# A change to a kernel

A Trainium2 kernel in Tile for eight cores. Each change is traced through the code before it is run; then its result is given, and at the end why.

## The inputs

From the reference program:

~~~python
kernel_name = 'mk_macaron_d1_jaxref_r8_aba1bb'
~~~

The reference program's inputs, by name, type and shape, before any split over the cores:

~~~text
L0_attn_x: bfloat16 [16, 256, 128]
L0_attn_w_q: bfloat16 [16, 128, 64]
L0_attn_w_k: bfloat16 [16, 128, 64]
L0_attn_w_v: bfloat16 [16, 128, 64]
L0_attn_w_o: bfloat16 [1024, 128]
L0_ffn_gate_weight: bfloat16 [8, 128]
L0_ffn_ln_gamma: bfloat16 [128]
L0_ffn_ln_beta: bfloat16 [128]
L0_ffn_wi: bfloat16 [8, 128, 512]
L0_ffn_wo: bfloat16 [8, 512, 128]
L0_ffn_conf_w1: bfloat16 [64, 128]
L0_ffn_conf_b1: bfloat16 [64]
L0_ffn_conf_w2: bfloat16 [1, 64]
L0_ffn_conf_b2: bfloat16 [1]
L0_ffn_comp_w: bfloat16 [1, 128]
L0_ffn_comp_b: bfloat16 [1]
~~~

## The kernel

This version passes the check below.

~~~python
import concourse.bass as bass
import concourse.tile as tile
from concourse import mybir
from concourse.libnrt import get_dma_mask_from_physical, logical_to_physical_core_id
from concourse.masks import make_identity
F32 = mybir.dt.float32
BF = mybir.dt.bfloat16
F16 = mybir.dt.float16
ALU = mybir.AluOpType
ACTF = mybir.ActivationFunctionType
AX = mybir.AxisListType
EPS = 1e-5
NE = 8
CAP = 256
NSLOT = 1024
LIM = 128
BIG = 16384.0
RLO, RHI = 1e-30, 1e30
I32 = mybir.dt.int32
ALL = [list(range(8))]
def input_shard_spec():
    return {"L0_attn_x": (("core_a", "core_b", "hbm"), None, None)}
def kernel(tc, ins, outs):
    nc = tc.nc
    ins = {k: v[tuple(slice(None) for _ in v.shape)] for k, v in ins.items()}
    outs = [o[tuple(slice(None) for _ in o.shape)] for o in outs]
    V, S, T, G = nc.vector, nc.scalar, nc.tensor, nc.gpsimd
    with (
        tc.sbuf_pool(name="cst", bufs=1) as cst,
        tc.sbuf_pool(name="wk", bufs=1) as wk,
        tc.sbuf_pool(name="rot", bufs=2) as rot,
        tc.psum_pool(name="pa", bufs=2) as pa,
        tc.psum_pool(name="pb", bufs=4) as pb,
        tc.manual_schedule(engines={mybir.EngineType.PE, mybir.EngineType.Activation, mybir.EngineType.DVE}),
    ):
        def psA(dtype=F32, w=1024):
            return pa.tile([128, w], dtype, name="psA", tag="psA")
        def psB(dtype=F32, w=512):
            return pb.tile([128, w], dtype, name="psB", tag="psB")
        X = wk.tile([128, 4, 128], BF, name="X")
        gw = cst.tile([10, 128], BF, name="gw")
        nc.sync.dma_start(out=X[:].rearrange("p (b r) h -> p b r h", b=2),
                          in_=ins["L0_attn_x"].rearrange("b (p r) h -> p b r h", r=2))
        nc.scalar.dma_start(out=gw[0:8, :], in_=ins["L0_ffn_gate_weight"])
        nc.scalar.dma_start(out=gw[8:9, :], in_=ins["L0_ffn_ln_gamma"].rearrange("(o h) -> o h", o=1))
        nc.sync.dma_start(out=gw[9:10, :], in_=ins["L0_ffn_ln_beta"].rearrange("(o h) -> o h", o=1))
        WI = cst.tile([128, NE, 512], BF, name="WI")
        WO = cst.tile([128, NE, 4, 128], BF, name="WO")
        nc.sync.dma_start(out=WI[:], in_=ins["L0_ffn_wi"].rearrange("e h i -> h e i"))
        nc.sync.dma_start(out=WO[:], in_=ins["L0_ffn_wo"].rearrange("e (p c) h -> p e c h", c=4))
        WQ = cst.tile([128, 16, 64], BF, name="WQ")
        WK = cst.tile([128, 16, 64], BF, name="WK")
        WV = cst.tile([128, 16, 64], BF, name="WV")
        WP = cst.tile([128, 8, 128], BF, name="WP")
        WIv = WI[:].rearrange("h e (i c) -> h e i c", c=4)
        S.preload_act_table_set("natural_log_exp_and_others")
        ones = cst.tile([128, 512], BF, name="ones")
        V.memset(ones[:], 1.0)
        nlim = cst.tile([128, 1], F32, name="nlim")
        V.memset(nlim[:], -float(LIM))
        mhalf = cst.tile([128, 2], F32, name="mhalf")
        V.memset(mhalf[:], -0.5)
        pid = V.partition_id()
        idb = cst.tile([128, 128], BF, name="idb")
        make_identity(nc, idb[:])
        tie = cst.tile([128, NE], F32, name="tie")
        G.iota(tie[:], pattern=[[1, NE]], base=0, channel_multiplier=0, allow_small_or_imprecise_dtypes=True)
        us = cst.tile([128, 128], BF, name="us")
        G.affine_select(out=us[:], in_=ones[:, 0:128], pattern=[[1, 128]], compare_op=ALU.is_gt, fill=0.0,
                        base=0, channel_multiplier=-1)
        ui = cst.tile([128, 128], BF, name="ui")
        G.affine_select(out=ui[:], in_=ones[:, 0:128], pattern=[[1, 128]], compare_op=ALU.is_ge, fill=0.0,
                        base=0, channel_multiplier=-1)
        usb = cst.tile([128, 128], BF, name="usb")
        G.affine_select(out=usb[:], in_=us[:], pattern=[[1, 128]], compare_op=ALU.not_equal, fill=-BIG,
                        base=0, channel_multiplier=-1)
        bigc = cst.tile([128, 16], BF, name="bigc")
        G.memset(bigc[:], BIG / 128)
        ec = cst.tile([128, 2, 8], BF, name="ec")
        G.iota(ec[:], pattern=[[0, 2], [1, 8]], base=0, channel_multiplier=0, allow_small_or_imprecise_dtypes=True)
        class Moe:
            pass
        def warm(n, w=512):
            p = psB()
            for _ in range(n):
                T.matmul(p[:, 0:w], ones[:, 0:128], ones[:, 0:w], start=True, stop=True)
        def m_new(x, nm):
            M = Moe()
            M.x, M.nm = x, nm
            for f in ("st", "mv", "r", "nb", "xn", "xnT", "mx", "oh", "d", "rk", "slot", "base", "pl", "pr", "cnt", "rx", "pd"):
                setattr(M, f, {})
            M.rkt = wk.tile([128, 4, 8], F32, name=nm + "rkt")
            M.gkt = wk.tile([128, 4], F32, name=nm + "gkt")
            M.dt = wk.tile([128, 4, 8], F32, name=nm + "dt")
            return M
        def tl(M, f, b, shape, dt=F32):
            if b in getattr(M, f):
                return getattr(M, f)[b]
            t = wk.tile(shape, dt, name=f"{M.nm}{f}{b}")
            getattr(M, f)[b] = t
            return t
        def m_stat(M, b, i):
            if i == 0:
                tl(M, "st", b, [128, 2, 6])
                tl(M, "mv", b, [128, 2, 2])
            V.bn_stats(out=M.st[b][:, i, :], in_=M.x[b][:, i, :])
            if i == 1:
                for k in range(2):
                    V.bn_aggr(out=M.mv[b][:, k, :], in_=M.st[b][:, k, :])
        def rsqrt(out, v, eps, nm):
            a = wk.tile([128, 2], F32, name=nm)
            G.tensor_scalar(out=a[:], in0=v, scalar1=eps, scalar2=None, op0=ALU.add)
            G.tensor_tensor(out=out, in0=a[:], in1=mhalf[:], op=ALU.pow)
        def m_rs(M, b, two=True):
            rx = tl(M, "rx", b, [128, 2])
            rsqrt(rx[:], M.mv[b][:, :, 1], EPS * EPS / (1.0 + EPS) if two else EPS, f"{M.nm}a{b}")
            if not two:
                M.r[b] = rx
        def m_r1(M, b):
            rsqrt(tl(M, "r", b, [128, 2])[:], M.mv[b][:, :, 1], EPS, f"{M.nm}a1{b}")
        def m_xn(M, b, engines):
            r, mv = M.rx[b], M.mv[b]
            xn = tl(M, "xn", b, [128, 2, 128], BF)
            if "S" in engines:
                nb = tl(M, "nb", b, [128, 2])
                V.scalar_tensor_tensor(out=nb[:], in0=mv[:, :, 0], scalar=-1.0, in1=r[:], op0=ALU.mult,
                                       op1=ALU.mult)
            for i in range(2):
                if engines[i] == "S":
                    S.activation(xn[:, i, :], M.x[b][:, i, :], ACTF.Identity, scale=r[:, i:i + 1],
                                 bias=nb[:, i:i + 1])
                else:
                    (V if engines[i] == "V" else G).tensor_scalar(
                        out=xn[:, i, :], in0=M.x[b][:, i, :], scalar1=mv[:, i, 0:1], scalar2=r[:, i:i + 1],
                        op0=ALU.subtract, op1=ALU.mult)
        def m_tr(M, b):
            pt = psB(BF, 1024)
            for i in range(2):
                T.transpose(pt[:, i * 128:(i + 1) * 128], M.xn[b][:, i, :], idb[:])
            xnT = tl(M, "xnT", b, [128, 256], BF)
            V.tensor_copy(xnT[:], pt[:, 0:256])
        def mm(o, l, rr, st=False, last=False):
            T.matmul(o, l, rr, start=st, stop=last, skip_group_check=True)
        def m_logit(M, b):
            pl = M.pl[b] = psB()
            for i, g in enumerate((bh, bl)):
                mm(pl[:, 0:16], ones[:, 0:128], g[:].rearrange("p j e -> p (j e)"), st=i == 0)
            for i in range(2):
                for g in (gh, gl):
                    mm(pl[:, 8 * i:8 * i + 8], M.xnT[b][:, i * 128:(i + 1) * 128], g[:], last=g is gl)
        def b8(t2):
            return t2.unsqueeze(2).to_broadcast([128, 2, 8])
        def be(t8):
            return t8.unsqueeze(1).to_broadcast([128, 2, 8])
        def m_top(M, b):
            L = M.pl[b][:, 0:16].rearrange("p (j e) -> p j e", j=2)
            mx = tl(M, "mx", b, [128, 2])
            V.tensor_reduce(out=mx[:], in_=L, axis=AX.X, op=ALU.max)
            oh = tl(M, "oh", b, [128, 2, 8], BF)
            V.tensor_tensor(out=oh[:], in0=L, in1=b8(mx[:]), op=ALU.is_ge)
            d = M.dt[:, 2 * b:2 * b + 2, :]
            V.tensor_tensor(out=d, in0=L, in1=b8(mx[:]), op=ALU.subtract)
            S.activation(d, d, ACTF.Exp)
        def m_rank0(M, b):
            pr = M.pr[b] = psB()
            mm(pr[:, 0:16], ones[:, 0:128], bigc[:], st=True)
            mm(pr[:, 16:32].rearrange("p (j e) -> p j e", j=2), ones[:, 0:128], ec[:])
            if b == 1:
                for q in range(2):
                    mm(pr[:, 0:32].rearrange("p (g e) -> p g e", g=4), ones[:, 0:128],
                       M.oh[0][:, q, :].unsqueeze(1).to_broadcast([128, 4, 8]))
        def m_rank(M, b):
            pr = M.pr[b]
            oh = M.oh[b]
            f = oh[:].rearrange("p j e -> p (j e)")
            both = pr[:, 0:32].rearrange("p (r j e) -> p r j e", r=2, j=2)
            mm(pr[:, 0:16], usb[:], f)
            mm(pr[:, 16:32], ui[:], f)
            mm(both[:, :, 0, :], us[:], be(oh[:, 1, :]))
            mm(both[:, :, 1, :], ui[:], be(oh[:, 0, :]), last=True)
            if b == 1:
                pc = psB()
                for q in range(4):
                    mm(pc[:, 0:8], ones[:, 0:128], M.oh[q // 2][:, q % 2, :], st=q == 0, last=q == 3)
                S.copy(tl(M, "cnt", 0, [128, 8])[:], pc[:, 0:8])
                M.over = wk.tile([128, 1], F32, name=M.nm + "ov")
                S.activation(wk.tile([128, 8], F32, name=M.nm + "oj")[:], pc[:, 0:8], ACTF.Relu, bias=nlim[:],
                             accum_out=M.over[:])
        def m_slot(M, b):
            pr = M.pr[b]
            sl = wk.tile([128, 2, 8], F32, name=f"{M.nm}sl{b}")
            V.tensor_copy(M.rkt[:, 2 * b:2 * b + 2, :], pr[:, 0:16].rearrange("p (j e) -> p j e", j=2))
            V.scalar_tensor_tensor(out=sl[:], in0=M.rkt[:, 2 * b:2 * b + 2, :], scalar=float(LIM),
                                   in1=pr[:, 16:32].rearrange("p (j e) -> p j e", j=2), op0=ALU.is_lt, op1=ALU.mult)
            V.tensor_reduce(out=tl(M, "slot", b, [128, 2])[:], in_=sl[:], axis=AX.X, op=ALU.add)
        def m_base(M, b):
            hr = wk.tile([128, 2, 2], F32, name=f"{M.nm}hr{b}")
            G.tensor_scalar(out=hr[:, 0, :], in0=M.r[b][:, 0:2], scalar1=0.5, scalar2=1.0, op0=ALU.mult, op1=ALU.add)
            G.tensor_tensor(out=hr[:, 1, :], in0=M.mv[b][:, :, 0], in1=M.r[b][:, 0:2], op=ALU.mult)
            G.tensor_scalar(out=hr[:, 1, :], in0=hr[:, 1, :], scalar1=-0.5, scalar2=None, op0=ALU.mult)
            base = tl(M, "base", b, [128, 2, 128])
            for i in range(2):
                G.tensor_scalar(out=base[:, i, :], in0=M.x[b][:, i, :], scalar1=hr[:, 0, i:i + 1],
                                scalar2=hr[:, 1, i:i + 1], op0=ALU.mult, op1=ALU.add)
        def m_dsel(M, hf, j):
            V.tensor_scalar(out=M.D[:, hf, j, :], in0=iota[:, hf * 512:(hf + 1) * 512],
                            scalar1=M.slot[j // 2][:, j % 2:j % 2 + 1], scalar2=None, op0=ALU.is_equal)
        def m_disp(M, hf, j):
            if j == 0:
                M.pd[hf] = psB()
            T.matmul(M.pd[hf][:], M.xn[j // 2][:, j % 2, :], M.D[:, hf, j, :], start=j == 0, stop=j == 3)
        def second(M):
            r2 = wk.tile([128, 4, 8], F32, name="o_r2", tag="o_r2")
            for b in range(2):
                rb = r2[:, 2 * b:2 * b + 2, :]
                V.tensor_scalar(out=rb, in0=M.rkt[:, 2 * b:2 * b + 2, :], scalar1=float(LIM - 1), scalar2=0.0, op0=ALU.subtract,
                                op1=ALU.max)
                V.tensor_tensor(out=rb, in0=rb, in1=M.oh[b][:], op=ALU.mult)
            with tc.For_i(0, NE, 1) as e:
                s2 = wk.tile([128, 4], F32, name="o_s2", tag="o_s2")
                V.tensor_copy(s2[:], r2[:, :, bass.ds(e, 1)].rearrange("p j o -> p (j o)"))
                D2 = wk.tile([128, 4, 128], BF, name="o_D2", tag="o_D2")
                p2 = psB()
                c2 = psB(BF, 1024)
                for j in range(4):
                    V.tensor_scalar(out=D2[:, j, :], in0=iota[:, 0:128], scalar1=s2[:, j:j + 1], scalar2=None,
                                    op0=ALU.is_equal)
                    T.matmul(p2[:, 0:128], M.xn[j // 2][:, j % 2, :], D2[:, j, :], start=j == 0, stop=j == 3)
                for j in range(4):
                    T.transpose(c2[:, j * 128:(j + 1) * 128], D2[:, j, :], idb[:])
                C2 = wk.tile([128, 512], BF, name="o_C2", tag="o_C2")
                V.tensor_copy(C2[:], c2[:, 0:512])
                X2 = wk.tile([128, 128], BF, name="o_X2", tag="o_X2")
                V.tensor_scalar(out=X2[:], in0=p2[:, 0:128], scalar1=gam, scalar2=bet, op0=ALU.mult, op1=ALU.add)
                wi2 = wk.tile([128, 512], BF, name="o_wi", tag="o_wi")
                V.tensor_copy(wi2[:], WI[:, bass.ds(e, 1), :].rearrange("h o i -> h (o i)"))
                wo2 = wk.tile([128, 4, 128], BF, name="o_wo", tag="o_wo")
                V.tensor_copy(wo2[:], WO[:, bass.ds(e, 1), :, :].rearrange("p o c h -> p (o c) h"))
                wi2v = wi2[:].rearrange("h (i c) -> h i c", c=4)
                h2 = psA()
                for c in range(4):
                    T.matmul(h2[:, c * 128:(c + 1) * 128], wi2v[:, :, c], X2[:], start=True, stop=True)
                H2 = wk.tile([128, 4, 128], BF, name="o_H2", tag="o_H2")
                S.activation(H2[:].rearrange("p c t -> p (c t)"), h2[:, 0:512], ACTF.Gelu)
                o2 = h2[:, 512:640]
                for c in range(4):
                    T.matmul(o2, H2[:, c, :], wo2[:, c, :], start=c == 0, stop=c == 3)
                e2 = wk.tile([128, 128], BF, name="o_e2", tag="o_e2")
                V.tensor_copy(e2[:], o2)
                q2 = psA()
                for j in range(4):
                    T.matmul(q2[:, j * 128:(j + 1) * 128], C2[:, j * 128:(j + 1) * 128], e2[:], start=True, stop=True)
                for j in range(4):
                    V.scalar_tensor_tensor(out=M.base[j // 2][:, j % 2, :], in0=q2[:, j * 128:(j + 1) * 128],
                                           scalar=M.gkt[:, j:j + 1], in1=M.base[j // 2][:, j % 2, :], op0=ALU.mult, op1=ALU.add)
        def m_alloc(M):
            M.D = wk.tile([128, 2, 4, 512], BF, name="D", tag="D")
            M.XT = [wk.tile([128, w], BF, name=f"XT{i}", tag=f"XT{i}") for i, w in enumerate((256, 256, 512))]
            M.C = wk.tile([128, NE, 512], BF, name="C", tag="C")
        def m_main(M, emit, done, pre=None, last=False):
            nm = M.nm
            D, XT, C = M.D, M.XT, M.C
            cnt = M.cnt[0]
            flag = wk.tile([128, 1], I32, name=nm + "flag")
            G.tensor_scalar(out=flag[:], in0=M.over[:], scalar1=0.5, scalar2=None, op0=ALU.is_gt)
            every = wk.tile([128, 8, 8], F32, name=nm + "every")
            with tc.collective(replica_groups=ALL, shared_outs=[every[:]], sems=1) as cc:
                (rs,) = cc.sems
                cc.remote_dma_broadcast_einops(every[:], cnt[:], remote_sem=rs, repeat="R p e -> S p R e")
                cc.wait_inc(rs, 16, acquire=[every[:]])
            S.preload_act_table(ACTF.Gelu)
            s16 = wk.tile([128, 4], F16, name=nm + "s16")
            phs, eos, pos = {}, {}, {}
            sm = wk.tile([128, 4], F32, name=nm + "sm")
            off = wk.tile([128, 8], F32, name=nm + "off")
            em = wk.tile([128, 8, 8], F32, name=nm + "em")
            wt = wk.tile([128, 4], F32, name=nm + "wt")
            gr = wk.tile([128, 4, 8], F32, name=nm + "gr")
            def gates(k):
                if k == 0:
                    V.tensor_reduce(out=sm[:], in_=M.dt[:], axis=AX.X, op=ALU.add)
                    V.tensor_tensor(out=em[:], in0=every[:].rearrange("p r e -> p e r"),
                                    in1=mask[:].unsqueeze(1).to_broadcast([128, 8, 8]), op=ALU.mult)
                elif k == 1:
                    V.reciprocal(wt[:], sm[:])
                    V.tensor_reduce(out=off[:], in_=em[:], axis=AX.X, op=ALU.add)
                elif k == 2:
                    V.tensor_tensor(out=gr[:], in0=M.rkt[:], in1=off[:].unsqueeze(1).to_broadcast([128, 4, 8]),
                                    op=ALU.add)
                    V.tensor_scalar(out=gr[:], in0=gr[:], scalar1=float(CAP), scalar2=0.5, op0=ALU.is_lt, op1=ALU.mult)
                else:
                    V.tensor_reduce(out=M.gkt[:], in_=gr[:], axis=AX.X, op=ALU.add)
                    V.tensor_tensor(out=M.gkt[:], in0=M.gkt[:], in1=wt[:], op=ALU.mult)
            def ffn1(k):
                ph = phs[k] = psA()
                for a in range(2):
                    e = 2 * k + a
                    q = (e % 2 if e < 4 else e % 4) * 128
                    for c in range(4):
                        o = a * 512 + c * 128
                        T.matmul(ph[:, o:o + 128], WIv[:, e, :, c], XT[min(k, 2)][:, q:q + 128], start=True, stop=True)
            Hs = {}
            def gelu(k):
                H = Hs[k] = rot.tile([128, 2, 4, 128], BF, name="H", bufs=3)
                S.activation(H[:].rearrange("p a c t -> p (a c t)"), phs[k][:], ACTF.Gelu)
            def ffn2(k):
                po = pos[k] = psB()
                for a in range(2):
                    for c in range(4):
                        T.matmul(po[:, a * 128:(a + 1) * 128], Hs[k][:, a, c, :], WO[:, 2 * k + a, c, :],
                                 start=c == 0, stop=c == 3)
            def evac(k):
                eo = eos[k] = rot.tile([128, 256], BF, name="eo", bufs=3)
                V.tensor_copy(eo[:], pos[k][:, 0:256])
            def onehots(k):
                for e in (2 * k, 2 * k + 1):
                    V.tensor_scalar(out=C[:, e, :], in0=bc[:], scalar1=pidx[:, e:e + 1], scalar2=None, op0=ALU.is_equal)
            def disp(hf):
                for j in range(4):
                    if (hf, j) not in done:
                        m_dsel(M, hf, j)
                for j in range(4):
                    if (hf, j) not in done:
                        m_disp(M, hf, j)
            disp(0)
            more = nc.values_load(flag[0:1, 0:1], min_val=0, max_val=1)
            for k in range(2):
                S.activation(XT[k][:], M.pd[0][:, k * 256:(k + 1) * 256], ACTF.Identity, scale=gam, bias=bet)
            if pre:
                pre()
            for b in range(2):
                if b not in M.base:
                    m_base(M, b)
            with tc.If(more > 0):
                for k in range(4):
                    gates(k)
                second(M)
            disp(1)
            V.tensor_scalar(out=XT[2][:], in0=M.pd[1][:], scalar1=gam, scalar2=bet, op0=ALU.mult, op1=ALU.add)
            for b in range(2):
                S.copy(s16[:, 2 * b:2 * b + 2], M.slot[b][:])
            ffn1(0)
            gelu(0)
            pbc = psB(F16, 1024)
            for j in range(4):
                T.transpose(pbc[:, j * 128:(j + 1) * 128], s16[:, j:j + 1].to_broadcast([128, 128]), id16[:])
            bc = wk.tile([128, 512], F16, name=nm + "bc")
            V.tensor_copy(bc[:], pbc[:, 0:512])
            ffn1(1)
            gelu(1)
            onehots(0)
            onehots(1)
            ffn1(2)
            gelu(2)
            ffn2(0)
            evac(0)
            onehots(2)
            gates(0)
            pcs = [psB(), psB()]
            def comb(k):
                for j in range(4):
                    for a in range(2):
                        i = j % 2
                        T.matmul(pcs[j // 2][:, i * 128:(i + 1) * 128], C[:, 2 * k + a, j * 128:(j + 1) * 128],
                                 eos[k][:, a * 128:(a + 1) * 128], start=(k == 0 and a == 0 and i == 0),
                                 stop=(k == 3 and a == 1), skip_group_check=True)
            ffn1(3)
            gelu(3)
            ffn2(1)
            comb(0)
            evac(1)
            gates(1)
            onehots(3)
            ffn2(2)
            comb(1)
            evac(2)
            gates(2)
            ffn2(3)
            comb(2)
            evac(3)
            gates(3)
            comb(3)
            if not last:
                S.preload_act_table_set("natural_log_exp_and_others")
            for b in range(2):
                for i in range(2):
                    emit(2 * b + i, pcs[b][:, i * 128:(i + 1) * 128], M.gkt[:, 2 * b + i:2 * b + i + 1], M.base[b][:, i, :])
        M1 = m_new([X[:, 0:2, :], X[:, 2:4, :]], "m1")
        for j in range(4):
            m_stat(M1, j // 2, j % 2)
        m_rs(M1, 0)
        m_rs(M1, 1)
        pgw = psB(BF, 1024)
        T.transpose(pgw[:, 0:10], gw[:], idb[0:10, 0:10])
        gate10 = cst.tile([128, 10], F32, name="gate10")
        S.copy(gate10[:], pgw[:, 0:10])
        gate, gam, bet = gate10[:, 0:8], gate10[:, 8:9], gate10[:, 9:10]
        G.tensor_scalar(out=gam, in0=gam, scalar1=(1.0 + EPS) ** -0.5, scalar2=None, op0=ALU.mult)
        gg = cst.tile([128, 8], F32, name="gg")
        G.tensor_scalar(out=gg[:], in0=gate, scalar1=gam, scalar2=None, op0=ALU.mult)
        gh = cst.tile([128, 8], BF, name="gh")
        gl = cst.tile([128, 8], BF, name="gl")
        G.tensor_copy(gh[:], gg[:])
        G.tensor_tensor(out=gl[:], in0=gg[:], in1=gh[:], op=ALU.subtract)
        bg = cst.tile([128, 8], F32, name="bg")
        G.tensor_scalar(out=bg[:], in0=gate, scalar1=bet, scalar2=None, op0=ALU.mult)
        G.tensor_scalar(out=tie[:], in0=tie[:], scalar1=-(2.0 ** -24), scalar2=None, op0=ALU.mult)
        G.tensor_tensor(out=bg[:], in0=bg[:], in1=tie[:], op=ALU.add)
        bh = cst.tile([128, 2, 8], BF, name="bh")
        bl = cst.tile([128, 2, 8], BF, name="bl")
        bgb = bg[:].unsqueeze(1).to_broadcast([128, 2, 8])
        G.tensor_copy(bh[:], bgb)
        G.tensor_tensor(out=bl[:], in0=bgb, in1=bh[:], op=ALU.subtract)
        iota = cst.tile([128, NSLOT], F16, name="iota")
        G.iota(iota[:], pattern=[[1, NSLOT]], base=1, channel_multiplier=0, allow_small_or_imprecise_dtypes=True)
        id16 = cst.tile([128, 128], F16, name="id16")
        G.tensor_copy(id16[:], idb[:])
        pidx = cst.tile([128, NE], F32, name="pidx")
        G.iota(pidx[:], pattern=[[128, NE]], base=1, channel_multiplier=1, allow_small_or_imprecise_dtypes=True)
        mtab = cst.tile([128, 8, 8], F32, name="mtab")
        G.memset(mtab[:], 1.0)
        G.affine_select(out=mtab[:], in_=mtab[:], pattern=[[1, 8], [-1, 8]], compare_op=ALU.is_gt, fill=0.0,
                        base=0, channel_multiplier=0)
        vaug = wk.tile([128, 4, 16, 65], BF, name="vaug")
        G.memset(vaug[:, :, :, 64:65], 1.0)
        m_xn(M1, 0, "VS")
        m_xn(M1, 1, "VS")
        m_r1(M1, 0)
        m_r1(M1, 1)
        warm(4)
        m_tr(M1, 0)
        m_tr(M1, 1)
        warm(1)
        m_logit(M1, 0)
        m_logit(M1, 1)
        m_rank0(M1, 0)
        m_top(M1, 0)
        m_top(M1, 1)
        warm(1)
        m_rank(M1, 0)
        m_rank0(M1, 1)
        m_rank(M1, 1)
        warm(3)
        m_slot(M1, 0)
        m_slot(M1, 1)
        for w, src in ((WQ, ins["L0_attn_w_q"].rearrange("h d k -> d h k")),
                       (WK, ins["L0_attn_w_k"].rearrange("h d k -> d h k")),
                       (WV, ins["L0_attn_w_v"].rearrange("h d k -> d h k")),
                       (WP, ins["L0_attn_w_o"].rearrange("(c p) d -> p c d", p=128))):
            V.memset(w[0:1, 0, 0:1], 0.0)
            nc.sync.dma_start(out=w[:], in_=src)
        m_alloc(M1)
        mask = cst.tile([128, 8], F32, name="mask")
        x1 = [wk.tile([128, 2, 128], F32, name=f"x1{b}") for b in range(2)]
        A = m_new(x1, "at")
        def emit1(j, pcj, wkj, basej):
            b, i = divmod(j, 2)
            V.scalar_tensor_tensor(out=x1[b][:, i, :], in0=pcj, scalar=wkj, in1=basej, op0=ALU.mult, op1=ALU.add)
            if i == 1:
                if b == 1:
                    m_xn(A, 0, "VS")
                m_stat(A, b, 0)
                m_stat(A, b, 1)
                m_rs(A, b, two=False)
        m_main(M1, emit1, (), pre=lambda: V.tensor_copy(
            mask[:], mtab[:, bass.ds(pid, 1), :].rearrange("p a r -> p (a r)")))
        base2 = {}
        x2 = [wk.tile([128, 2, 128], F32, name=f"x2{b}") for b in range(2)]
        QK = wk.tile([128, 16, 512], BF, name="QK")
        wqf = WQ[:].rearrange("d h k -> d (h k)")
        wkf = WK[:].rearrange("d h k -> d (h k)")
        wvf = WV[:].rearrange("d h k -> d (h k)")
        def a_base(b):
            hr = wk.tile([128, 2, 2], F32, name=f"athr{b}")
            G.tensor_scalar(out=hr[:, 0, :], in0=A.r[b][:, 0:2], scalar1=1.0, scalar2=None, op0=ALU.add)
            G.tensor_tensor(out=hr[:, 1, :], in0=A.mv[b][:, :, 0], in1=A.r[b][:, 0:2], op=ALU.mult)
            G.tensor_scalar(out=hr[:, 1, :], in0=hr[:, 1, :], scalar1=-1.0, scalar2=None, op0=ALU.mult)
            bs = base2[b] = wk.tile([128, 2, 128], F32, name=f"base2{b}")
            for i in range(2):
                G.tensor_scalar(out=bs[:, i, :], in0=x1[b][:, i, :], scalar1=hr[:, 0, i:i + 1],
                                scalar2=hr[:, 1, i:i + 1], op0=ALU.mult, op1=ALU.add)
        def vproj(j, hf, on_dve=False):
            p = psB()
            T.matmul(p[:], A.xnT[j // 2][:, (j % 2) * 128:(j % 2 + 1) * 128], wvf[:, hf * 512:(hf + 1) * 512],
                     start=True, stop=True)
            (V.tensor_copy if on_dve else S.copy)(vaug[:, j, hf * 8:(hf + 1) * 8, 0:64],
                                                  p[:].rearrange("p (h k) -> p h k", h=8))
        def qkproj(u):
            b, hp = divmod(u, 8)
            p = psB()
            ps = (p, psB() if u == 0 else p)
            for i, w in enumerate((wqf, wkf)):
                T.matmul(ps[i][:, i * 256:(i + 1) * 256], w[:, hp * 128:(hp + 1) * 128], A.xnT[b][:], start=True,
                         stop=True)
            if u == 0:
                V.tensor_copy(QK[:, u, 0:256], ps[0][:, 0:256])
                S.copy(QK[:, u, 256:512], ps[1][:, 256:512])
            else:
                V.tensor_copy(QK[:, u, :], p[:])
        PTs, zns, zts, paccs = {}, {}, {}, {}
        rcs = wk.tile([128, 16, 4], F32, name="rcs")
        def score(u):
            ps = psA()
            for mi in range(2):
                for a in range(2):
                    T.matmul(ps[:, a * 512 + mi * 256:a * 512 + mi * 256 + 256],
                             QK[64 * a:64 * a + 64, u, 256 + mi * 128:256 + mi * 128 + 128],
                             QK[64 * a:64 * a + 64, u, 0:256], start=True, stop=True)
            PT = PTs[u] = rot.tile([128, 2, 2, 256], BF, name="PT", bufs=3)
            S.activation(PT[:].rearrange("p a m q -> p (a m q)"), ps[:], ACTF.Exp, scale=0.125)
        def pv(u, mid=None):
            b, hp = divmod(u, 8)
            PT = PTs[u]
            pz = psB()
            for qt in range(2):
                for a in range(2):
                    o = (qt * 2 + a) * 65
                    for mi in range(2):
                        T.matmul(pz[:, o:o + 65], PT[:, a, mi, qt * 128:(qt + 1) * 128],
                                 vaug[:, 2 * b + mi, 2 * hp + a, :], start=mi == 0, stop=mi == 1)
            pzv = pz[:, 0:260].rearrange("p (g k) -> p g k", g=4)
            rc = rcs[:, u, :]
            V.reciprocal(rc, pzv[:, :, 64])
            if mid:
                mid()
            if hp % 2 == 0:
                zns[u // 2] = rot.tile([128, 2, 256], BF, name="zn", bufs=3)
            V.tensor_tensor(out=zns[u // 2][:, :, (hp % 2) * 128:(hp % 2 + 1) * 128].rearrange(
                                "p q (a k) -> p q a k", a=2),
                            in0=pzv[:, :, 0:64].rearrange("p (q a) k -> p q a k", q=2),
                            in1=rc.rearrange("p (q a) -> p q a", q=2).unsqueeze(3).to_broadcast([128, 2, 2, 64]),
                            op=ALU.mult)
        def ztr(g):
            pzt = psB(BF, 1024)
            for qt in range(2):
                for c in range(2):
                    T.transpose(pzt[:, (qt * 2 + c) * 128:(qt * 2 + c + 1) * 128],
                                zns[g][:, qt, c * 128:(c + 1) * 128], idb[:])
            zT = zts[g] = rot.tile([128, 512], BF, name="zT", bufs=6)
            V.tensor_copy(zT[:], pzt[:, 0:512])
        def zproj(g):
            b, k = divmod(g, 4)
            if k == 0:
                paccs[b] = psB()
            po = paccs[b]
            for qt in range(2):
                for c in range(2):
                    mm(po[:, qt * 128:(qt + 1) * 128], zts[g][:, (qt * 2 + c) * 128:(qt * 2 + c + 1) * 128],
                       WP[:, 2 * k + c, :], st=k == 0 and c == 0 and qt == 0, last=k == 3 and c == 1)
        M3 = m_new(x2, "m3")
        fin = [wk.tile([128, 7, 256], BF, name=f"fin{b}") for b in range(2)]
        def clear_fin(k):
            for f in fin:
                V.memset(f[0:1, k, 0:1], 0.0)
                G.memset(f[:, k, :], 0.0)
        def zout(b):
            for i in range(2):
                V.tensor_tensor(out=x2[b][:, i, :], in0=paccs[b][:, i * 128:(i + 1) * 128], in1=base2[b][:, i, :],
                                op=ALU.add)
        def attn_max():
            QKF = QK[:].rearrange("p u t -> p (u t)")
            VF = vaug[:].rearrange("p j h k -> p j (h k)")
            Z2 = wk.tile([128, 4, 1024], BF, name="g_Z")
            with tc.For_i(0, 8, 1) as hp:
                qk = wk.tile([128, 2, 512], BF, name="g_q", tag="g_q")
                vd = wk.tile([128, 4, 130], BF, name="g_v", tag="g_v")
                for b in range(2):
                    V.tensor_copy(qk[:, b, :], QKF[:, bass.ds(hp * 512 + b * 4096, 512)])
                V.tensor_copy(vd[:], VF[:, :, bass.ds(hp * 130, 130)])
                for b in range(2):
                    for a in range(2):
                        for qt in range(2):
                            p = slice(64 * a, 64 * a + 64)
                            ps = psB()
                            T.matmul(ps[:, 0:256], qk[p, b, qt * 128:qt * 128 + 128],
                                     qk[p, b, 256:512], start=True, stop=True)
                            nm = wk.tile([128, 1], F32, name="g_nm", tag="g_nm")
                            V.tensor_reduce(out=nm[:], in_=ps[:, 0:256], axis=AX.X, op=ALU.max)
                            V.tensor_scalar(out=nm[:], in0=nm[:], scalar1=-0.125, scalar2=None, op0=ALU.mult)
                            P = wk.tile([128, 256], BF, name="g_P", tag="g_P")
                            S.activation(P[:], ps[:, 0:256], ACTF.Exp, scale=0.125, bias=nm[:])
                            pt = psB(BF, 1024)
                            for mi in range(2):
                                T.transpose(pt[:, mi * 128:(mi + 1) * 128], P[:, mi * 128:(mi + 1) * 128], idb[:])
                            PT = wk.tile([128, 256], BF, name="g_PT", tag="g_PT")
                            V.tensor_copy(PT[:], pt[:, 0:256])
                            pz = psB()
                            for mi in range(2):
                                T.matmul(pz[:, 0:65], PT[:, mi * 128:(mi + 1) * 128],
                                         vd[:, 2 * b + mi, a * 65:a * 65 + 65],
                                         start=mi == 0, stop=mi == 1)
                            rc = wk.tile([128, 1], F32, name="g_rc", tag="g_rc")
                            V.reciprocal(rc[:], pz[:, 64:65])
                            V.tensor_scalar(out=Z2[:, 2 * b + qt, bass.ds(hp * 128 + a * 64, 64)],
                                            in0=pz[:, 0:64], scalar1=rc[:], scalar2=None, op0=ALU.mult)
            for j in range(4):
                zt = wk.tile([128, 1024], BF, name="g_zt", tag="g_zt")
                pt = psB(BF, 1024)
                for c in range(8):
                    T.transpose(pt[:, c * 128:(c + 1) * 128], Z2[:, j, c * 128:(c + 1) * 128], idb[:])
                V.tensor_copy(zt[:], pt[:])
                po = psB()
                for c in range(8):
                    T.matmul(po[:, 0:128], zt[:, c * 128:(c + 1) * 128], WP[:, c, :], start=c == 0, stop=c == 7)
                V.tensor_tensor(out=x2[j // 2][:, j % 2, :], in0=po[:, 0:128], in1=base2[j // 2][:, j % 2, :], op=ALU.add)
        m_xn(A, 1, "GG")
        warm(5)
        m_tr(A, 0)
        warm(1)
        qkproj(0)
        qkproj(1)
        vproj(0, 0)
        score(0)
        vproj(1, 0)
        qkproj(2)
        a_base(0)
        a_base(1)
        todo = {
            1: [lambda: m_tr(A, 1)],
            2: [lambda: vproj(0, 1)],
            3: [lambda: vproj(1, 1), lambda: clear_fin(0), lambda: clear_fin(1)],
            4: [lambda: clear_fin(2)],
            5: [lambda: vproj(2, 0), lambda: clear_fin(3)],
            6: [lambda: vproj(3, 0), lambda: clear_fin(4)],
            7: [lambda: vproj(2, 1), lambda: clear_fin(5)],
            8: [lambda: vproj(3, 1), lambda: clear_fin(6)],
            11: [lambda: [zproj(g) for g in range(4)], lambda: zout(0), lambda: m_stat(M3, 0, 0), lambda: m_stat(M3, 0, 1)],
            12: [lambda: m_rs(M3, 0), lambda: m_xn(M3, 0, "GG")],
            13: [lambda: m_r1(M3, 0)],
            14: [lambda: m_base(M3, 0)],
            15: [lambda: ztr(6), lambda: m_tr(M3, 0), lambda: m_alloc(M3)],
        }
        for u in range(16):
            if u + 1 < 16:
                score(u + 1)
            nxt = (lambda: qkproj(u + 3)) if u + 3 < 16 else None
            if u > 0:
                pv(u - 1, nxt)
            else:
                nxt()
            if u >= 4 and u % 2 == 0:
                ztr((u - 4) // 2)
            for f in todo.get(u, ()):
                f()
        inr = wk.tile([128, 64], BF, name="inr")
        aflag = wk.tile([128, 1], I32, name="aflag")
        def in_range():
            rcf = rcs[:].rearrange("p u g -> p (u g)")
            V.tensor_scalar(out=inr[:], in0=rcf, scalar1=RLO, scalar2=None, op0=ALU.is_ge)
            V.scalar_tensor_tensor(out=inr[:], in0=rcf, scalar=RHI, in1=inr[:], op0=ALU.is_le, op1=ALU.mult)
        m_logit(M3, 0)
        zproj(4)
        pv(15)
        zproj(5)
        zproj(6)
        m_top(M3, 0)
        m_rank0(M3, 0)
        ztr(7)
        m_rank(M3, 0)
        in_range()
        warm(1)
        zproj(7)
        zout(1)
        pok = psB()
        T.matmul(pok[:, 0:64], ones[:, 0:128], inr[:], start=True, stop=True)
        lowest = wk.tile([128, 1], F32, name="lowest")
        V.tensor_reduce(out=lowest[:], in_=pok[:, 0:64], axis=AX.X, op=ALU.min)
        warm(6)
        m_stat(M3, 1, 0)
        V.tensor_scalar(out=aflag[:], in0=lowest[:], scalar1=127.5, scalar2=None, op0=ALU.is_lt)
        m_stat(M3, 1, 1)
        m_rs(M3, 1)
        m_slot(M3, 0)
        unsafe = nc.values_load(aflag[0:1, 0:1], min_val=0, max_val=1)
        with tc.If(unsafe > 0):
            attn_max()
            for b in range(2):
                m_stat(M3, b, 0)
                m_stat(M3, b, 1)
                m_rs(M3, b)
            m_xn(M3, 0, "SG")
            m_tr(M3, 0)
            m_logit(M3, 0)
            m_top(M3, 0)
            m_rank0(M3, 0)
            m_rank(M3, 0)
            m_slot(M3, 0)
            m_r1(M3, 0)
            m_base(M3, 0)
        m_xn(M3, 1, "VS")
        m_dsel(M3, 0, 0)
        m_dsel(M3, 0, 1)
        warm(2)
        m_r1(M3, 1)
        m_tr(M3, 1)
        m_disp(M3, 0, 0)
        m_dsel(M3, 1, 0)
        m_logit(M3, 1)
        m_rank0(M3, 1)
        m_disp(M3, 0, 1)
        m_disp(M3, 1, 0)
        m_top(M3, 1)
        m_dsel(M3, 1, 1)
        m_rank(M3, 1)
        m_disp(M3, 1, 1)
        warm(2)
        m_slot(M3, 1)
        x3 = [wk.tile([128, 2, 128], BF, name=f"x3{b}") for b in range(2)]
        def emit3(j, pcj, wkj, basej):
            V.scalar_tensor_tensor(out=x3[j // 2][:, j % 2, :], in0=pcj, scalar=wkj, in1=basej, op0=ALU.mult, op1=ALU.add)
        m_main(M3, emit3, ((0, 0), (0, 1), (1, 0), (1, 1)), last=True)
        o = outs[0].rearrange("(r b) (p a) h -> p r b (a h)", b=2, a=2)
        with tc.collective(replica_groups=ALL, shared_outs=[fin[0][:], fin[1][:]], sems=2) as cc:
            for arm in tc.SwitchCoreId([mybir.EngineType.Pool], n=128):
                rank = arm.logical % 8
                phys = [logical_to_physical_core_id(arm.logical - rank + q) for q in range(8)]
                masks = [get_dma_mask_from_physical(phys[q], phys[0]) for q in range(8)]
                if rank:
                    for b in range(2):
                        cc.remote_dma(fin[b][:, rank - 1, :], x3[b][:].rearrange("p j h -> p (j h)"),
                                      remote_sem=cc.sems[b], pid=phys[0] % 8, routing_id=arm.pa.rid,
                                      dma_engine_mask=masks[rank])
                else:
                    cc.wait_entry_barrier(synchronizes=[fin[0][:], fin[1][:]])
                    for b in range(2):
                        cc.wait_inc(cc.sems[b], sum(bin(m).count("1") for m in masks[1:]), acquire=[fin[b][:]])
        for b in range(2):
            nc.scalar.dma_start(out=o[:, 0, b], in_=x3[b][:].rearrange("p a h -> p (a h)"))
        for b in range(2):
            nc.sync.dma_start(out=o[:, 1:8, b], in_=fin[b][:])
~~~

## The check

Each version is built for the chip and then run in the instruction-level simulator with its race detector on. The run must end, and the outputs must be finite and agree with the reference within bounds. A version can fail by a data race, a semaphore race, a deadlock, NaN or inf, wrong values, a read of memory that it has not written, or a refusal by the build. The simulator fills memory that was never written with NaN and refuses most reads of bytes that still belong to an earlier tile. Tile gives a tile its slot at its first write; tiles of one tag take their slots in the order in which the code first writes them, while other ready work may be reordered; a deadlock over slots is found when the kernel is built. The race detector takes semaphore waits and drains, with what follows from them, as order. Queue order serves between TensorE's matmuls and transposes, except in the row-tile case below; on another engine it does not order a compute instruction's write after an earlier compute instruction's read, whatever the distance. It also counts as data races, when nothing orders them, two engines on one PSUM bank and 32-partition quadrant, reads included; two matmuls from different row tiles of one tiling mode into one bank and quadrant; and two Pool instructions in which different Q7 cores both read or both write the same 16 partitions, the cores being counted from each operand's start partition. A wait on an engine's compute instruction covers its earlier compute instructions. Most reads of SBUF or PSUM bytes last written under another tensor's name are refused, padding included.

## Change 1, to the kernel above

~~~diff
--- before.py
+++ after.py
@@ -56,10 +56,10 @@
         S.preload_act_table_set("natural_log_exp_and_others")
         ones = cst.tile([128, 512], BF, name="ones")
         V.memset(ones[:], 1.0)
-        nlim = cst.tile([128, 1], F32, name="nlim")
-        V.memset(nlim[:], -float(LIM))
-        mhalf = cst.tile([128, 2], F32, name="mhalf")
-        V.memset(mhalf[:], -0.5)
+        eps1 = cst.tile([128, 1], F32, name="eps1")
+        V.memset(eps1[:], EPS)
+        eps2 = cst.tile([128, 1], F32, name="eps2")
+        V.memset(eps2[:], EPS * EPS)
         pid = V.partition_id()
         idb = cst.tile([128, 128], BF, name="idb")
         make_identity(nc, idb[:])
@@ -107,17 +107,19 @@
             if i == 1:
                 for k in range(2):
                     V.bn_aggr(out=M.mv[b][:, k, :], in_=M.st[b][:, k, :])
-        def rsqrt(out, v, eps, nm):
-            a = wk.tile([128, 2], F32, name=nm)
-            G.tensor_scalar(out=a[:], in0=v, scalar1=eps, scalar2=None, op0=ALU.add)
-            G.tensor_tensor(out=out, in0=a[:], in1=mhalf[:], op=ALU.pow)
         def m_rs(M, b, two=True):
-            rx = tl(M, "rx", b, [128, 2])
-            rsqrt(rx[:], M.mv[b][:, :, 1], EPS * EPS / (1.0 + EPS) if two else EPS, f"{M.nm}a{b}")
+            a = wk.tile([128, 2], F32, name=f"{M.nm}a{b}")
+            if two:
+                S.activation(a[:], M.mv[b][:, :, 1], ACTF.Ln, scale=1.0 + EPS, bias=eps2[:])
+            else:
+                S.activation(a[:], M.mv[b][:, :, 1], ACTF.Ln, bias=eps1[:])
+            S.activation(tl(M, "rx", b, [128, 2])[:], a[:], ACTF.Exp, scale=-0.5)
             if not two:
-                M.r[b] = rx
+                M.r[b] = M.rx[b]
         def m_r1(M, b):
-            rsqrt(tl(M, "r", b, [128, 2])[:], M.mv[b][:, :, 1], EPS, f"{M.nm}a1{b}")
+            a = wk.tile([128, 2], F32, name=f"{M.nm}a1{b}")
+            S.activation(a[:], M.mv[b][:, :, 1], ACTF.Ln, bias=eps1[:])
+            S.activation(tl(M, "r", b, [128, 2])[:], a[:], ACTF.Exp, scale=-0.5)
         def m_xn(M, b, engines):
             r, mv = M.rx[b], M.mv[b]
             xn = tl(M, "xn", b, [128, 2, 128], BF)
@@ -183,15 +185,15 @@
                 for q in range(4):
                     mm(pc[:, 0:8], ones[:, 0:128], M.oh[q // 2][:, q % 2, :], st=q == 0, last=q == 3)
                 S.copy(tl(M, "cnt", 0, [128, 8])[:], pc[:, 0:8])
-                M.over = wk.tile([128, 1], F32, name=M.nm + "ov")
-                S.activation(wk.tile([128, 8], F32, name=M.nm + "oj")[:], pc[:, 0:8], ACTF.Relu, bias=nlim[:],
-                             accum_out=M.over[:])
         def m_slot(M, b):
             pr = M.pr[b]
             sl = wk.tile([128, 2, 8], F32, name=f"{M.nm}sl{b}")
             V.tensor_copy(M.rkt[:, 2 * b:2 * b + 2, :], pr[:, 0:16].rearrange("p (j e) -> p j e", j=2))
             V.scalar_tensor_tensor(out=sl[:], in0=M.rkt[:, 2 * b:2 * b + 2, :], scalar=float(LIM),
                                    in1=pr[:, 16:32].rearrange("p (j e) -> p j e", j=2), op0=ALU.is_lt, op1=ALU.mult)
+            if b == 1:
+                M.over = wk.tile([128, 1], F32, name=M.nm + "ov")
+                V.tensor_reduce(out=M.over[:], in_=M.cnt[0][:], axis=AX.X, op=ALU.max)
             V.tensor_reduce(out=tl(M, "slot", b, [128, 2])[:], in_=sl[:], axis=AX.X, op=ALU.add)
         def m_base(M, b):
             hr = wk.tile([128, 2, 2], F32, name=f"{M.nm}hr{b}")
@@ -237,17 +239,18 @@
                 wo2 = wk.tile([128, 4, 128], BF, name="o_wo", tag="o_wo")
                 V.tensor_copy(wo2[:], WO[:, bass.ds(e, 1), :, :].rearrange("p o c h -> p (o c) h"))
                 wi2v = wi2[:].rearrange("h (i c) -> h i c", c=4)
-                h2 = psA()
+                h2 = psB()
                 for c in range(4):
                     T.matmul(h2[:, c * 128:(c + 1) * 128], wi2v[:, :, c], X2[:], start=True, stop=True)
                 H2 = wk.tile([128, 4, 128], BF, name="o_H2", tag="o_H2")
                 S.activation(H2[:].rearrange("p c t -> p (c t)"), h2[:, 0:512], ACTF.Gelu)
-                o2 = h2[:, 512:640]
+                o2t = psB()
+                o2 = o2t[:, 0:128]
                 for c in range(4):
                     T.matmul(o2, H2[:, c, :], wo2[:, c, :], start=c == 0, stop=c == 3)
                 e2 = wk.tile([128, 128], BF, name="o_e2", tag="o_e2")
                 V.tensor_copy(e2[:], o2)
-                q2 = psA()
+                q2 = psB()
                 for j in range(4):
                     T.matmul(q2[:, j * 128:(j + 1) * 128], C2[:, j * 128:(j + 1) * 128], e2[:], start=True, stop=True)
                 for j in range(4):
@@ -262,7 +265,7 @@
             D, XT, C = M.D, M.XT, M.C
             cnt = M.cnt[0]
             flag = wk.tile([128, 1], I32, name=nm + "flag")
-            G.tensor_scalar(out=flag[:], in0=M.over[:], scalar1=0.5, scalar2=None, op0=ALU.is_gt)
+            G.tensor_scalar(out=flag[:], in0=M.over[:], scalar1=float(LIM), scalar2=None, op0=ALU.is_gt)
             every = wk.tile([128, 8, 8], F32, name=nm + "every")
             with tc.collective(replica_groups=ALL, shared_outs=[every[:]], sems=1) as cc:
                 (rs,) = cc.sems
@@ -324,8 +327,9 @@
                         m_disp(M, hf, j)
             disp(0)
             more = nc.values_load(flag[0:1, 0:1], min_val=0, max_val=1)
-            for k in range(2):
+            def xt(k):
                 S.activation(XT[k][:], M.pd[0][:, k * 256:(k + 1) * 256], ACTF.Identity, scale=gam, bias=bet)
+            xt(0)
             if pre:
                 pre()
             for b in range(2):
@@ -335,6 +339,7 @@
                 for k in range(4):
                     gates(k)
                 second(M)
+            xt(1)
             disp(1)
             V.tensor_scalar(out=XT[2][:], in0=M.pd[1][:], scalar1=gam, scalar2=bet, op0=ALU.mult, op1=ALU.add)
             for b in range(2):
@@ -388,14 +393,11 @@
         M1 = m_new([X[:, 0:2, :], X[:, 2:4, :]], "m1")
         for j in range(4):
             m_stat(M1, j // 2, j % 2)
-        m_rs(M1, 0)
-        m_rs(M1, 1)
         pgw = psB(BF, 1024)
         T.transpose(pgw[:, 0:10], gw[:], idb[0:10, 0:10])
         gate10 = cst.tile([128, 10], F32, name="gate10")
         S.copy(gate10[:], pgw[:, 0:10])
         gate, gam, bet = gate10[:, 0:8], gate10[:, 8:9], gate10[:, 9:10]
-        G.tensor_scalar(out=gam, in0=gam, scalar1=(1.0 + EPS) ** -0.5, scalar2=None, op0=ALU.mult)
         gg = cst.tile([128, 8], F32, name="gg")
         G.tensor_scalar(out=gg[:], in0=gate, scalar1=gam, scalar2=None, op0=ALU.mult)
         gh = cst.tile([128, 8], BF, name="gh")
@@ -411,6 +413,8 @@
         bgb = bg[:].unsqueeze(1).to_broadcast([128, 2, 8])
         G.tensor_copy(bh[:], bgb)
         G.tensor_tensor(out=bl[:], in0=bgb, in1=bh[:], op=ALU.subtract)
+        m_rs(M1, 0)
+        m_rs(M1, 1)
         iota = cst.tile([128, NSLOT], F16, name="iota")
         G.iota(iota[:], pattern=[[1, NSLOT]], base=1, channel_multiplier=0, allow_small_or_imprecise_dtypes=True)
         id16 = cst.tile([128, 128], F16, name="id16")
~~~

### Trace

1. Hunks in order.
 - Constants: `nlim` and `mhalf` go; `eps1`, `eps2` ([128,1] F32, pool `cst`) come.
 - `rsqrt` on Pool goes; `m_rs`, `m_r1` become ScalarE Ln then Exp through `a` (names `{nm}a{b}`, `{nm}a1{b}`).
 - `m_rank`: the Relu with `accum_out` goes, with tile `oj`.
 - `m_slot`: for b==1 a VectorE max over `M.cnt[0]` writes `M.over`.
 - `second`: `h2`, `q2` move from tag psA to psB; `o2` gets its own psB tile.
 - `flag` threshold becomes 128.
 - `xt(1)` moves below the `tc.If`.
 - The `gam` rescale goes; `m_rs(M1, ·)` moves below `bl`.

2. Constants. Does any line still read a removed name? `mhalf` was read only in `rsqrt`, `nlim` only in the removed Relu. `V.memset(eps1[:], EPS)` and the `eps2` memset precede every `m_rs`, and Tile tracks the VectorE to ScalarE dependency. A [128,1] SBUF bias is legal for an ACTIVATE.

3. Arithmetic of `m_rs`. The Trainium skill's ScalarE page gives `func(scale * in + bias)`. With `two`, Ln takes v(1+EPS)+EPS², and Exp with scale -0.5 gives (v(1+EPS)+EPS²)^-0.5. The former pair was (v+EPS²/(1+EPS))^-0.5 in `rx` and (1+EPS)^-0.5 in `gam`; the product is identical. Does any reader of `gam` miss the factor? Its readers are `gg`, `xt`, `XT[2]` and `X2`, and every one multiplies something derived from `xn`, which now carries the factor. `bet` is added unscaled in both versions. The attention norm (`two=False`) uses v+EPS and never `gam`, and `m_r1` uses v+EPS. The formula closes; only rounding differs.

4. How much rounding? The same skill page gives exp a maximum of 165 ULP on [1,2), about 2e-5 relative, far below a bf16 step. The scale is common to one token's row, so expert order within a row moves only through an occasional bf16 rounding of `xn` or against the small bias term. A near-tie could flip, but no systematic error appears.

5. Tables. Is Ln ever run with a set lacking it? `S.preload_act_table_set("natural_log_exp_and_others")` opens the kernel; M1's `m_rs` and `m_r1` come before `S.preload_act_table(ACTF.Gelu)` in `m_main`. `emit1` calls `m_rs(A, ·)` after `if not last: S.preload_act_table_set(...)`. All M3 norms precede the second `m_main`. The set holds exp and ln, so the new functions sit in the active set each time.

6. First writes and ordering of `rx`. M1: four `m_stat` calls fill `mv[0]`, `mv[1]`; the moved `m_rs` reads `mv[:, :, 1]` ([128,2], step 2) and writes `rx`; `m_xn(M1, 0, "VS")` comes later in the text. In `emit1`, `m_rs(A,0)` is traced at j=1 and `m_xn(A,0)` at j=3. At u=12, `m_rs(M3,0)` follows the statistics of u=11 and precedes `m_xn(M3,0,"GG")`. `M.r[b] = M.rx[b]` is set after `tl` creates the tile. Each read has an earlier writer under the same name.

7. Can the new ScalarE position stall an engine cycle? At u=12 ScalarE has issued the Exp of `score(13)`, then waits for VectorE's statistics of u=11. Those need `zout(0)`, hence `zproj(0..3)`, hence `ztr(3)` at u=10 and `pv(7)`. All are earlier in text, so no edge goes forward. In `If(unsafe)`, `m_rs` makes `m3a0` again; the earlier tile's last reader is the earlier Exp, before the block, so its single slot is released.

8. `M.over`. `m_rank(M,1)` copies `pc` to `cnt` on ScalarE; `m_slot(M,1)` then reduces [128,8] to [128,1] with max. `m_slot(·,1)` is called once per M, outside any `If`, so `M.over` exists before `m_main`. The ones matmul puts the same counts in every partition. Formerly sum(relu(cnt-128)) > 0.5; now max(cnt) > 128. For integers: cnt=128 gives 0 both ways, 129 gives 1 both ways. Pool reads SBUF only. `pc` loses one reader, and its last is now `S.copy`.

9. `gate10`. With the in-place Pool write gone, `gam` is the value ScalarE copied from `pgw`, column 8, the gamma row. `gg` reads it after that copy. Closed by `S.copy(gate10[:], pgw[:, 0:10])`.

10. PSUM slots in `second`. Capacity: psA 2×2 banks and psB 4×1 make 8 banks, unchanged. `h2` and `q2` need 512 F32 columns, one 2 KiB bank, and `o2t` needs 128.
 The pressing question: `M.pd[0]` is now held across the `If` for `xt(1)`; do five psB tiles fit beside it?
 M1: `pd[0]` holds one slot, three are free. M3: `pd[0]` and `pd[1]` (begun by `m_disp(M3,1,0)`) hold two, two are free. `pr`, `pl`, `pc` had their last readers in `m_slot`, `m_top` and `S.copy`.

11. M3, trip e=0, two free slots s, t. `p2` takes s and `c2` takes t. VectorE copies `C2` (t free) and writes `X2` (s free). `h2` takes one; its matmuls need `X2` and `wi2`, both earlier. Gelu reads `h2`. `o2t` takes the other slot; `e2` frees it. `q2` takes `h2`'s slot, already free after Gelu, or the other. The four base updates read `q2`. Trips e=3 and e=7 repeat, since every tile's last reader lies in the body. At most two loop tiles are live together.

12. Would a strict ring of slots instead hand `h2` the bank of `pd[0]`, whose reader `xt(1)` is behind the block? Tile allocates from a free pool. The printed code agrees: `paccs[1]` opens at `zproj(4)` and stays live to `zout(1)`, while `pv(15)`, `m_rank0`, `ztr(7)` and `warm(1)` each open a psB tile, four in all, before `zproj(7)`. A four-slot ring would need `paccs[1]`'s slot at that warm. So live tiles are skipped.

13. Bank conflicts in the loop. `h2`, `o2t`, `q2` occupy different banks from any live tile; reuse waits for the prior reader. Formerly `o2` shared a two-bank tile with `h2`. No pair of engines meets unsynchronised.

14. `xt(1)` after the `If`. It reads `pd[0]` columns 256:512, untouched by `second`, and writes `XT[1]`, first read by `ffn1(1)` after `ffn1(0)`. `disp(1)` for M1 then takes another psB slot; `pbc` and `pcs` come after `pd[0]` and `pd[1]` are read out. It closes.

15. Weighing. The riskiest change is holding `pd[0]` across `second` while three more tiles draw on psB; the `C2` and `X2` reads, both before `h2`, leave enough slots. The remaining exposure is a near-tie routing flip from Ln/Exp rounding. No fault follows from the printed lines, so the forecast is a pass.

Verdict before the run: it passes the check (chance of passing: 85 in 100).

### Result

The version deadlocked.

~~~text
concourse.bass_interp.DeadlockException: Deadlock detected!
Tile psB_409 (needed by I-380, BassTileConditionalBlock from kernel.py::338) is waiting for a slot of tag 'psB' (without tag= or offset=, a tile's tag is its name) of pool 'pb' (bufs=4); only 1 of that tag's slots is held (by psB_345), but this control-flow block can't start until as many are free as its body uses.
If the tiles on a line above must be live at the same time, raise bufs= for their tag or give some of them another tag.
Core 0, ins I-454, InstActivation from kernel.py::331 deadlocked waiting for instruction I-380, BassTileConditionalBlock from kernel.py::338 to start in instruction I-454
Core 0, ins I-455, InstTensorScalarPtr from kernel.py::208 deadlocked waiting for instruction I-380, BassTileConditionalBlock from kernel.py::338 to start in instruction I-455
Core 0, ins I-456, InstTensorScalarPtr from kernel.py::208 deadlocked waiting for instruction I-455, InstTensorScalarPtr from kernel.py::208 to start in instruction I-456
Core 0, ins I-457, InstTensorScalarPtr from kernel.py::208 deadlocked waiting for instruction I-456, InstTensorScalarPtr from kernel.py::208 to start in instruction I-457
Core 0, ins I-460, InstMatmult from kernel.py::213 deadlocked waiting for instruction I-455, InstTensorScalarPtr from kernel.py::208 to complete in instruction I-460
Core 0, ins I-460, InstMatmult from kernel.py::213 deadlocked waiting for instruction I-380, BassTileConditionalBlock from kernel.py::338 to start in instruction I-460
Core 0, ins I-460, InstMatmult from kernel.py::213 deadlocked waiting for instruction I-446, InstMatmult from kernel.py::255 to start in instruction I-460
Core 0, ins I-461, InstMatmult from kernel.py::213 deadlocked waiting for instruction I-456, InstTensorScalarPtr from kernel.py::208 to complete in instruction I-461
Core 0, ins I-461, InstMatmult from kernels/tile_own_a4763
~~~

## Trying a fix

The block at line 338, likely `tc.If(more > 0)`, waits for `psB_409`: one psB slot is held by `psB_345`, and the block starts only when as many slots are free as its body uses. `xt(1)`, I-454 at line 331, is the reader that would release `M.pd[0]`, but it now stands behind the block. The change took the body from two psB tiles, `p2` and `c2`, to five with `h2`, `o2t` and `q2`; under `bufs=4` the body evidently claims all four, and three are free. Step 11 counted live tiles instead. Returning `xt(1)` alone would leave M3's `pd[1]` held. A repair must need at most the two slots left in M3. All psA tiles are read out there, so the three added tiles belong on psA. The printed message is cut.

~~~diff
--- before.py
+++ after.py
@@ -240,10 +240,10 @@
                 V.tensor_copy(wo2[:], WO[:, bass.ds(e, 1), :, :].rearrange("p o c h -> p (o c) h"))
                 wi2v = wi2[:].rearrange("h (i c) -> h i c", c=4)
-                h2 = psB()
+                h2 = psA()
                 for c in range(4):
                     T.matmul(h2[:, c * 128:(c + 1) * 128], wi2v[:, :, c], X2[:], start=True, stop=True)
                 H2 = wk.tile([128, 4, 128], BF, name="o_H2", tag="o_H2")
                 S.activation(H2[:].rearrange("p c t -> p (c t)"), h2[:, 0:512], ACTF.Gelu)
-                o2t = psB()
+                o2t = psA()
                 o2 = o2t[:, 0:128]
                 for c in range(4):
@@ -251,5 +251,5 @@
                 e2 = wk.tile([128, 128], BF, name="o_e2", tag="o_e2")
                 V.tensor_copy(e2[:], o2)
-                q2 = psB()
+                q2 = psA()
                 for j in range(4):
                     T.matmul(q2[:, j * 128:(j + 1) * 128], C2[:, j * 128:(j + 1) * 128], e2[:], start=True, stop=True)
~~~

The block then needs two psB slots. M1 holds one of four and M3 holds two, so both blocks can start, M3 with none to spare. On psA, `h2` and `o2t` take both slots; `q2` follows once the Gelu has read `h2`, and no psA tile is live across the block. `xt(1)` stays below it. What remains is the exact fit in M3 and a routing flip by rounding, which the deadlock hid; a pass is likely. Chance of passing: 84 in 100.

The patched version passed the check.

The run confirms that the block starts in both calls of `m_main`; the patched version was not run on a chip. The patch cures the fault and gives up the move of `h2` and `q2` to psB. "A repair must need at most the two slots left in M3" holds only while `xt(1)` stays below the block; moved above it, M3 has three. Whether a body of three psB tiles would then pass was not run.

## Why change 1 failed

What decides is when slots are claimed: a control-flow block waits before it starts until as many slots of a tag are free as its body uses, by the message's own words, and a slot comes free after its tile's last use, which for `pd[0]` is a read. Before the change both `XT` activations preceded the `If`, and the body took only `p2` and `c2` from psB, so even in M3, with `pd[1]` held, it fitted.

On a chip. The build stops while the instructions are being ordered, so no program exists and nothing reaches a chip.

The trace in hindsight. Step 11 went wrong in what it drew from "At most two loop tiles are live together". Slots freed inside the body do serve its later tiles, but the step took the number of tiles live together for the number of slots that must be free before the block starts. Step 10 had the right numbers (five tiles, three free in M1) and asked the right question.

Step 12 carried the free-pool argument from straight-line code to a control-flow block, where it does not decide. Step 14 closed `xt(1)` by its bytes alone and missed that the block itself waits for the slot of `pd[0]`. Step 15 rested on these.

The printed code showed the shape: five `psB()` calls in the body, `bufs=4`, and a tile filled by `disp(0)` before the `If` and last read after it. In M3 `pd[1]` is held too, leaving two slots. The patched version ran with exactly those two and passed; the failing version stopped at M1.

To carry over. When a change moves a tile's last read past an `If`, or adds tiles of that tag inside it, add the slots held across the block by tiles that its body does not use to those its body uses and compare with `bufs`. The body's share is not the most tiles live together in it, and it is not above `bufs` either: the patched body has three psA tiles on `bufs=2` and starts with both slots free.
